# A change to a kernel

A Trainium2 kernel in raw Bass. Each change is traced through the code before it is run; then its result is given, and at the end why.

## The inputs

From the reference program:

~~~python
kernel_name = 'mk_macaron_d1_jaxref_r8_beb9ea'
_drawn_inputs = setup_inputs
def setup_inputs(seed: int=0):
    np.random.seed(seed)
    _w = jnp.asarray
    def _L0_attn_setup():
        import jax, jax.numpy as jnp
        import numpy as np
        D_MODEL = 128
        N_HEAD = 16
        HEAD_DIM = D_MODEL // N_HEAD
        EPS = 1e-06
        B, T = (4, 128)
        def _eml(x, agg, eps=EPS):
            return jnp.log(jnp.abs(x) + eps) - jnp.log(agg + eps)
        def _split_heads(t):
            b, s, _ = t.shape
            return t.reshape(b, s, N_HEAD, HEAD_DIM).transpose(0, 2, 1, 3)
        key = jax.random.key(seed)
        k0, k1, k2, k3 = jax.random.split(key, 4)
        x = jax.random.normal(k0, (B, T, D_MODEL), dtype=jnp.float32)
        bound = 0.1 / np.sqrt(D_MODEL)
        w_qkv = jax.random.uniform(k1, (3 * D_MODEL, D_MODEL), jnp.float32, -bound, bound)
        w_ky = jax.random.uniform(k2, (D_MODEL, D_MODEL), jnp.float32, -bound, bound)
        w_proj = jax.random.uniform(k3, (D_MODEL, D_MODEL), jnp.float32, -bound, bound)
        return {'x': x, 'w_qkv': w_qkv, 'w_ky': w_ky, 'w_proj': w_proj}
    _L0_attn_in = _L0_attn_setup()
    def _L0_ffn_setup():
        import jax, jax.numpy as jnp
        import numpy as np
        S, N, D, F, E = (256, 8, 128, 512, 8)
        STD = 0.02
        key = jax.random.key(seed)
        ks = jax.random.split(key, 5)
        x = jax.random.normal(ks[0], (S, N, D), dtype=jnp.float32)
        Wg = jax.random.normal(ks[1], (E, D), dtype=jnp.float32) * STD
        W1 = jax.random.normal(ks[2], (E, F, D), dtype=jnp.float32) * STD
        b1 = jnp.zeros((E, F), dtype=jnp.float32)
        W2 = jax.random.normal(ks[3], (E, D, F), dtype=jnp.float32) * STD
        b2 = jnp.zeros((E, D), dtype=jnp.float32)
        return {'x': x, 'Wg': Wg, 'W1': W1, 'b1': b1, 'W2': W2, 'b2': b2}
    _L0_ffn_in = _L0_ffn_setup()
    _d = {'L0_attn_x': _L0_attn_in['x'], 'L0_attn_w_qkv': _L0_attn_in['w_qkv'], 'L0_attn_w_ky': _L0_attn_in['w_ky'], 'L0_attn_w_proj': _L0_attn_in['w_proj'], 'L0_ffn_Wg': _L0_ffn_in['Wg'], 'L0_ffn_W1': _L0_ffn_in['W1'], 'L0_ffn_b1': _L0_ffn_in['b1'], 'L0_ffn_W2': _L0_ffn_in['W2'], 'L0_ffn_b2': _L0_ffn_in['b2']}
    _x0 = _d['L0_attn_x']
    _d['L0_attn_x'] = jax.random.normal(jax.random.fold_in(jax.random.key(seed), 1), (4, 512, 128), dtype=_x0.dtype)
    del _x0
    return _d
def setup_inputs(seed=0):
    import zlib
    import numpy as np
    out = dict(_drawn_inputs(seed))
    spreads = {'L0_ffn_b1': (0.0, 0.8), 'L0_ffn_b2': (0.0, 0.457)}
    factors = {'L0_attn_w_qkv': 8.0,
     'L0_attn_w_ky': 8.0,
     'L0_attn_w_proj': 8.0,
     'L0_ffn_Wg': 2.965,
     'L0_ffn_W1': 5.925,
     'L0_ffn_W2': 5.367}
    for name, (base, spread) in spreads.items():
        noise = np.random.default_rng([zlib.crc32(name.encode()), seed]).standard_normal(out[name].shape)
        drawn = base * np.exp(spread * noise) if base else spread * noise
        out[name] = jnp.asarray(drawn.astype(out[name].dtype))
    for name, factor in factors.items():
        out[name] = (out[name] * factor).astype(out[name].dtype)
    return out
~~~

## The kernel

This version passes the check below. Parts that the changes do not touch are left out, as marked.

~~~python
import numpy as np
import concourse.bass as bass
from concourse import mybir
from contextlib import ExitStack
P = 128
NT = 16
NB, TB = 4, 4
SEQ = TB * P
E, F = 8, 512
FC = F // P
W1_W = F + FC
RING = 4
FETCHED, FASTER = 4, 7
NS = NT + E - 1
H, HD = 16, 8
HP = H // 2
TERMS = 3
Q_TERMS = (0, 0, 1, 1, 0, 2, 1, 2)
K_TERMS = (0, 1, 0, 1, 2, 0, 2, 1)
PRODUCTS = len(Q_TERMS)
KROWS = HD * PRODUCTS
# ... lines 22 to 24 left out
SCALE = float(1.0 / np.sqrt(HD))
# ... lines 26 to 28 left out
STEPS = NB * HP
LAG = HP + 4
# ... lines 31 to 39 left out
QUAD = 32
PJ_BANK = 4
SLOTS = (slice(0, 2), slice(2, 4), slice(4, 6))
TWO_SLOTS = LAG
AV_BANK = 6
QV_BANK = 6
WEIGH_TILES = (0, 1, 3, 2)
AO_COL = 256
J_OFF = {0: 0, 3: 512, 1: 640, 2: 1024}
HEAD_W = 1280
STACK_DMAS = 16 * PRODUCTS
A_AT = HP - 1
R_AT = A_AT + 1
Q_AT = R_AT + 1
C_AT = LAG + HP - 1
V_AT = C_AT + 1
N_AT = LAG + HP + 1
T_AT = N_AT + 1
P_AT = T_AT + 1
X_AT = P_AT + 1
END_STEP = (NB - 1) * HP + X_AT + 2
LN_PARTS = ((0, 0, 2), (0, 2, 4), (1, 0, 1), (1, 1, 4), (2, 0, 3), (2, 3, 4))
PROJECTIONS = ((0, 0), (1, 0), (2, 0), (0, 1), (1, 1), (2, 1), (0, 2), (0, 3), (1, 2), (1, 3), (2, 2), (2, 3))
STACKS = ((0, 1), (1, 2), (2, 3), (3, 4), (4, 5), (5, 6), (6, 8), (8, 10), (10, 12))
FIRST_PROJECTIONS = 3
FIRST_ROWS = 2
# ... lines 66 to 71 stand in the diff
TURN_BANK = ((0, 1, 0, 1), (0, 1, 0, 7), (7, 7, 0, 1))
def part_no(r, i):
    return r * len(ROUTE_TILES[0]) + i + 1
def leaving(v):
    return v - 3 if v % 2 == 1 and 0 <= v - 3 < STEPS else None
def fills_before(s):
    return 3 * min(s, STEPS) + 3 * max(0, min(s - LAG, STEPS))
def a_fill(s, g):
    return fills_before(s) + (2 * g + 1 if s >= LAG else g)
def b_fill(v, g):
    return fills_before(v + LAG) + (2 * g if v + LAG < STEPS else g)
FILLS = [(kind, s - (LAG if kind else 0), g) for s in range(STEPS + LAG) for g in range(3)
         for kind in (1, 0) if 0 <= s - (LAG if kind else 0) < STEPS]
# ... lines 85 to 91 stand in the diff
    return 8 * min(s, LAG) + 2 * max(s - LAG, 0)
def directs_before(s):
# ... lines 94 to 106 stand in the diff
    ds = bass.ds
    ctx = ExitStack()
    with ctx:
        def sb(name, shape, dt=f32):
            return ctx.enter_context(nc.sbuf_tensor(name, shape, dt))
        def sem(name):
            return ctx.enter_context(nc.semaphore(name))
        X = sb("X", [P, NT, P])
        R1 = sb("R1", [P, 8192])
        W1 = R1[:, 0:RING * W1_W].rearrange("p (r n) -> p r n", r=RING)
        W2 = R1[:, RING * W1_W:RING * W1_W + E * F]
        XN2 = R1[:, 0:2048].rearrange("p (n d) -> p n d", n=NT)
        XNT2 = R1[:, 2048:4096]
        REM = R1[:, 4096:5120].rearrange("p (r n) -> p r n", r=2)
        WB = R1[:, 0:5120].rearrange("p (r n) -> p r n", r=2)
        QP3 = R1[:, 5120:5888].bitcast(bf16).rearrange("p (t n) -> p t n", t=TERMS)
        AOT = R1[:, 5888:6400]
        AO = R1[:, 6400:6976].rearrange("p (i h c) -> p i h c", i=TB, h=H)
        NUM = R1[:, 6976:7488].rearrange("p (i h c) -> p i h c", i=TB, h=H)
        OT = R1[:, 7488:8000]
        QREM = OT
        stats = R1[:, 8000:8096].rearrange("p (n s) -> p n s", n=NT)
        mv = R1[:, 8096:8128].rearrange("p (n s) -> p n s", n=NT)
# ... lines 130 to 140 left out
        TC = R3[:, 20992:20992 + NT * TERMS * NS // 2].bitcast(bf16)\
# ... lines 142 to 144 left out
        RH = R3[:, 22528:23552].bitcast(bf16).rearrange("p (n r) -> p n r", n=NT)
# ... lines 146 to 148 left out
        HT = R3[:, 8960:9984].rearrange("p (r n) -> p r n", r=2)
# ... lines 150 to 166 left out
        QT = sb("QT", [P, NT, P])
        VF = sb("V", [P, NT * H * (HD + 1) + QUAD])
        V = VF[:, 0:NT * H * (HD + 1)].rearrange("p (n h c) -> p n h c", n=NT, h=H)
# ... lines 170 to 197 left out
        agg = sb("agg", [P, TB, 2, STEPS])
# ... lines 199 to 204 left out
        PS = ctx.enter_context(nc.psum_tensor("PS", [P, 8, 512], f32))
# ... lines 206 to 272 left out
        s_qps = sem("scaled_q_stacked")
# ... lines 274 to 276 left out
        s_mag = sem("magnitudes_of_act_ready")
# ... lines 278 to 282 left out
        s_aot = sem("av_out_of_psum")
        s_aotp = sem("av_transposed")
        s_ao = sem("av_copied")
# ... lines 286 to 320 left out
        def _(sp):
# ... lines 322 to 369 left out
            def scaled_q_stack(b):
                if b == 1:
                    sp.wait_ge(s_stk[6], STACK_DMAS)
                if b >= 2:
                    sp.wait_ge(s_pb, 6 * HP * (b - 1))
                for term, ready in enumerate((s_qhi, s_qmid, s_qlo)):
                    sp.wait_ge(ready, b + 1)
                    for t in rows_of(Q_TERMS, term):
                        sp.dma_start(QPS[stack_rows(t), (b + 1) % 2, :, :], QP3[:, term, :])\
                            .then_inc(s_qps, 16)
# ... lines 380 to 400 left out
            sp.wait_ge(s_pb, 6 * STEPS)
# ... lines 402 to 405 left out
            sp.wait_ge(s_aotp, STEPS // 2)
# ... lines 407 to 416 left out
        def _(pool):
# ... lines 418 to 490 left out
            def fetch_in_slot(r, t):
# ... lines 492 to 494 left out
                elif t < FASTER:
                    pool.wait_ge(s_up, r * NS + t - FETCHED)
                elif k == 0:
                    pool.wait_ge(s_y, r * NS + 3 * n + 1)
                elif k == 1:
                    pool.wait_ge(s_vx, r * NT + 3 * n + 4)
                elif k == 2:
# ... lines 502 to 526 left out
            for m in range(2):
                pool.tensor_copy(WH[:, m, :].rearrange("p (half r q) -> p half r q", half=2, r=2 * HD),
                                 WA[:, WCOL[m], :].rearrange("p (r half q) -> p half r q", half=2, r=2 * HD))\
# ... lines 530 to 547 left out
            def scale_q(b):
# ... lines 549 to 551 left out
                for i in range(TB):
                    q = QT[:, b * TB + i, :].rearrange("p (par d pair) -> p par d pair", par=2, d=HD)
                    r = spread(t4[:, i * H:(i + 1) * H].rearrange(
                        "p (par o pair) -> p par o pair", par=2, o=1), 2, HD)
                    pool.tensor_tensor(q, q, r, ALU.mult).then_inc(s_qsc, 1)
            def query_part(b, part):
                t0, t4, s_, u_, p_, den = (rt[:, j, :] for j in range(6))
                if part == 0:
# ... lines 560 to 564 left out
                link(pool.tensor_scalar(p_, p_, (1.0 / 5.0, 1.0 / 3.0, 1.0)[part - 1], None, ALU.add))
                if part == 3:
                    link(pool.tensor_tensor(p_, p_, s_, ALU.mult))
                    pool.tensor_scalar(ckf(b), p_, 2.0, None, ALU.mult).then_inc(s_ck, 1)
            def value_sums(b):
                if b == 0:
                    for i in (2, 3, 8):
                        pool.wait_ge(s_stk[i], STACK_DMAS)
# ... lines 573 to 575 left out
                of = [V[:, b * TB + i, :, 0:HD] for i in range(3)]
# ... lines 577 to 591 left out
            def scaled_q_terms(b):
                pool.wait_ge(s_qrem, b + 1)
                if b:
                    pool.wait_ge(s_qps, STACK_DMAS * b)
# ... lines 596 to 598 left out
            def normalise(b):
# ... lines 600 to 602 left out
                pool.wait_ge(s_ao, HP * (b + 1))
                if b == NB - 1:
                    pool.tensor_tensor(numf, numf, aof[:, :, 0:HD], ALU.add).then_inc(s_sum, 1)
                    return
                den = rt[:, 5, :]
                pool.tensor_tensor(den, den, aof[:, :, HD], ALU.add).then_inc(s_den, 1)
                link(pool.tensor_tensor(numf, numf, aof[:, :, 0:HD], ALU.add))
                pool.wait_ge(s_drec, b + 1)
                pool.tensor_tensor(numf, numf, spread(den.rearrange("p (n o) -> p n o", o=1), 2, HD),
# ... lines 612 to 621 left out
                    pattern = [[0, 2], [-1, P]]
                pool.affine_select(out=diagonal, in_=diagonal, compare_op=ALU.is_ge, fill=0.0, base=0,
                                   pattern=pattern, channel_multiplier=1).then_inc(s_clip, 1)
            def lower_triangle(v):
                pool.wait_ge(s_ln, 2 * v + 2)
                diagonal = weights(v)[:, :, J_OFF[2]:J_OFF[2] + P]
                pool.affine_select(out=diagonal, in_=diagonal, compare_op=ALU.is_ge, fill=0.0, base=0,
                                   pattern=[[0, 2], [1, P]], channel_multiplier=-1).then_inc(s_low, 1)
            def terms(s):
                m = s - 1 + FIRST_PROJECTIONS
                if s == 1:
                    second_term(2)
                    third_term(2)
                if 0 < s < A_AT:
                    second_term(m)
                    third_term(m)
                elif s == A_AT:
                    second_term(m)
                elif s == R_AT:
                    third_term(m - 1)
                    second_term(m)
                elif s == Q_AT:
                    third_term(m - 1)
# ... lines 645 to 651 stand in the diff
                    if at == (R_AT if b else A_AT):
                        agg_sums(b)
                    if at == R_AT and not LAG <= s < STEPS:
                        scale_q(b)
                    if at == Q_AT + (b in MIDDLE):
                        scaled_q_terms(b)
                    if at == (C_AT - 4 if b else C_AT - 5):
                        value_sums(b)
                    if at == V_AT:
                        key_counts(b)
                    if at == N_AT and s >= STEPS:
                        normalise(b)
                terms(s)
                for b in range(NB):
                    at = s - b * HP
                    if b in MIDDLE:
                        if at in (Q_AT + 2, Q_AT + 3, Q_AT + 4, Q_AT + 6):
                            query_part(b, min(at - Q_AT - 2, QUERY_PARTS - 1))
                    elif at == Q_AT:
                        for part in range(QUERY_PARTS):
                            query_part(b, part)
                if LAG <= s < STEPS:
                    for g in DIRECT:
# ... lines 675 to 682 left out
            pool.wait_ge(s_pa, TB * STEPS)
# ... lines 684 to 688 left out
        def _(act):
# ... lines 690 to 693 left out
            def deviations(part):
                _, b0, b1 = LN_PARTS[part]
                act.wait_ge(s_var, part + 1)
# ... lines 697 to 708 left out
            def gelu(r, s, k):
                act.wait_ge(s_up, s + (r * NS + 1))
                for c in range(FC):
                    if c == 0 and (not isinstance(s, int) or s >= 2):
                        act.wait_ge(s_dn, s + (r * NS - 1))
                    last = act.activation(HT[:, k % 2, c * P:(c + 1) * P],
                                          PS[:, k % 2, c * P:(c + 1) * P], ACT.Gelu,
                                          bias=W1[:, k, F + c:F + c + 1])
                last.then_inc(s_h, 1)
# ... lines 718 to 746 left out
            def first_term(m):
                u, c = m // 2, m % 2
                act.wait_ge(s_pj, m + 1)
                if u == 4:
                    for i in range(2):
                        act.wait_ge(s_stk0[i], STACK_DMAS)
                        act.wait_ge(s_stk[i], STACK_DMAS)
                if u == 5:
                    for i in (2, 3):
                        act.wait_ge(s_stk[i], STACK_DMAS)
# ... lines 757 to 785 left out
            def after(s):
                if s == 0:
                    for t in range(FIRST_ROWS):
                        q_rows(t)
                    first_term(2)
                if s == 2:
                    copy_xnt(1, 3, 4, XNT2)
                if s + FIRST_PROJECTIONS < len(PROJECTIONS):
                    first_term(s + FIRST_PROJECTIONS)
                if FIRST_ROWS <= s < NT // 2:
                    q_rows(s)
                if not LAG <= s < STEPS - 1:
                    late(s)
            def late(s):
                for b in range(NB):
                    if s == b * HP + T_AT:
                        act.wait_ge(s_ot, b + 1)
                        act.wait_ge(s_qlo, min(b + 2, NB))
                        act.activation(OT, PS[:, 7, :], ACT.Copy).then_inc(s_otc, 1)
            def exponentials(s, g):
                act.wait_ge(s_read, dve_reads(a_fill(s, g)))
                for i, at in Y_TILES[g]:
                    for par in range(2):
                        e = CL[g][:, par, at:at + (i + 1) * P]
                        act.activation(e, e, ACT.Exp, scale=SCALE,
                                       accum_out=aggf[:, ds(s + (2 * i + par) * STEPS, 1)])\
# ... lines 812 to 818 stand in the diff
            def direct_exponentials(s, g):
                act.wait_ge(s_pa, 6 * s + 2 * (g + 1))
                if s == LAG:
                    act.wait_ge(s_e, exps_before(LAG))
                else:
                    act.wait_ge(s_asum, directs_before(s - 1) + g)
                act.activation(CL[g][:, :, :], PS[:, SLOTS[slot(a_fill(s, g))], 0:Y_N[g]], ACT.Exp, scale=SCALE)\
                    .then_inc(s_exq, 1)
            def magnitudes(v):
                act.wait_ge(s_pb, 6 * v + 6)
                if v < 3:
                    act.wait_ge(s_read, dve_reads(b_fill(v, 0)))
                else:
                    act.wait_ge(s_av, TB * ((v - 3) // 2) + 4)
                act.activation(weights(v)[:, :, 2 * SEQ:HEAD_W], PS[:, SLOTS[slot(b_fill(v, 2))], 0:SEG_N[2]],
                               ACT.Abs).then_inc(s_mag, 1)
            def scaled_q(b):
                act.wait_ge(s_qt, b + 1)
                act.wait_ge(s_qps, STACK_DMAS * b)
                act.activation(QP3[:, 0, :], PS[:, 7, :], ACT.Copy).then_inc(s_qhi, 1)
            def av_out(v):
                act.wait_ge(s_av, TB * (v // 2 + 1))
                if v == 0:
                    act.wait_ge(s_stk[7], STACK_DMAS)
                else:
                    act.wait_ge(s_aotp, v // 2)
                act.activation(AOT, PS[:, AV_BANK, :], ACT.Copy).then_inc(s_aot, 1)
            for s in range(END_STEP):
                v = s - LAG
                if LAG <= s < STEPS:
                    for b in MIDDLE:
                        if s - b * HP == Q_AT + 1:
                            scaled_q(b)
                    if leaving(v) is not None:
                        av_out(leaving(v))
                    if v:
                        logs(v - 1, 1)
                    logs(v, 0)
                    if s > LAG:
                        late(s - 1)
                    direct_exponentials(s, 1)
                    exponentials(s, 0)
                    magnitudes(v)
                    direct_exponentials(s, 2)
                else:
                    if s > STEPS and leaving(v) is not None:
                        av_out(leaving(v))
                    if 1 <= v <= STEPS:
# ... lines 867 to 872 stand in the diff
                after(s)
                for b in range(2):
                    if s == TURN_AT[b]:
                        copy_xnt(2, b, b + 1, XNT1)
                if s == TURN_AT[2] + 1:
                    copy_xnt(2, 2, 3, XNT1)
                if s == LN_EARLY:
                    deviations(4)
                if s == LN_EARLY + 1:
                    normal_rows(0, 6, 3)
            copy_xnt(2, 3, 4, XNT1)
            deviations(5)
            tables(EXP_AND_LN)
            normal_rows(6, 12, 3)
            normal_rows(12, 16, 4)
            ffn(1)
        @block.vector
        def _(dve):
            done = [0]
            def mark(ins, times=1):
                done[0] += times
                ins.then_inc(s_dve, 1)
            def settle():
# ... lines 896 to 899 left out
            def moments(b):
                for n in range(b * TB, (b + 1) * TB):
                    mark(dve.bn_stats(stats[:, n, :], X[:, n, :]))
                settle()
                for n in range(b * TB, (b + 1) * TB):
                    mark(dve.bn_aggr(mv[:, n, :], stats[:, n, :]))
            def variance(part):
                _, b0, b1 = LN_PARTS[part]
# ... lines 908 to 910 left out
            def inverse(part):
                k, b0, b1 = LN_PARTS[part]
                var, std, inv, tmp = (lnt[:, j, b0 * TB:b1 * TB] for j in range(4))
                dve.wait_ge(s_std, part + 1)
# ... lines 915 to 922 left out
            def deviation(part):
                variance(part)
                inverse(part)
            def normal_rows(part, xn):
                _, b0, b1 = LN_PARTS[part]
# ... lines 928 to 930 left out
            def layer_norm(part, xn):
                deviation(part)
                normal_rows(part, xn)
# ... lines 934 to 941 left out
            def of_part(bank, n0, n1):
                return PS[:, bank, n0 * E:n1 * E].rearrange("p (n e) -> p n e", n=n1 - n0)
            def route_scores(r, i):
                n0, n1 = ROUTE_TILES[r][i]
                n, part = n1 - n0, part_no(r, i)
# ... lines 947 to 951 left out
                dve.wait_ge(s_sc, part)
                link(dve.reduce_max(mx_, scores, axis=AX))
                dve.tensor_tensor(sh_, scores, over_e(mx_), ALU.subtract).then_inc(s_sh, 1)
                dve.wait_ge(s_sh, part)
# ... lines 956 to 961 left out
            def route_ranks(r, i):
# ... lines 963 to 966 left out
                link(dve.tensor_tensor(posm_, of_part(RANK_BANKS[r][i], n0, n1), oh_, ALU.mult))
                link(dve.reduce_sum(posf[:, n0:n1], posm_, axis=AX))
            def slot_map(r):
                count = PS[:, RANK_BANKS[r][-1], NT * E:NT * E + E]
# ... lines 971 to 1046 left out
            def reloaded(b):
                dve.wait_ge(s_xg[b], 16)
                moments(b)
            def loaded(b):
                dve.wait_ge(s_x[b], 16)
                moments(b)
# ... lines 1053 to 1073 left out
            def v_rows(t):
                dve.wait_ge(s_qc, t + 1)
                for k in range(2):
                    dve.tensor_copy(V[:, 2 * t + k, :, 0:HD],
# ... lines 1078 to 1095 left out
            def clip_scores(s, g):
# ... lines 1097 to 1100 left out
                mask = MA[:, Y_MASK[g]:Y_MASK[g] + n].rearrange("p (o n) -> p o n", o=1)
                dve.scalar_tensor_tensor(
                    out=CL[g][:, :, :], in0=PS[:, SLOTS[slot(a_fill(s, g))], 0:n], scalar=-CLIP,
                    in1=spread(mask, 1, 2), op0=ALU.max, op1=ALU.min).then_inc(s_read, 1)
            def abs_scores(v, g):
                n, at = SEG_N[g], 512 * g
                dve.wait_ge(s_pb, 6 * v + 2 * (g + 1))
                if v == 2 and g == 0:
                    for i in (2, 3, 4, 5, 8):
                        dve.wait_ge(s_stk[i], STACK_DMAS)
                elif v >= 3:
                    dve.wait_ge(s_av, TB * ((v - 3) // 2) + (1, 3, 4)[g])
                mask = MB[:, SEG_MASK[g]:SEG_MASK[g] + n].rearrange("p (o n) -> p o n", o=1)
                dve.tensor_tensor(
                    weights(v)[:, :, at:at + n].bitcast(i32),
                    PS[:, SLOTS[slot(b_fill(v, g))], 0:n].bitcast(i32),
                    spread(mask, 1, 2), ALU.bitwise_and).then_inc(s_read, 1)
            def direct_sums(s, g):
                dve.wait_ge(s_clip, directs_before(s) + g)
                for i, at in Y_TILES[g]:
                    last = dve.reduce_sum(agg[:, i, :, s:s + 1].rearrange("p r o -> p (r o)"),
                                          CL[g][:, :, at:at + (i + 1) * P], axis=AX)
                last.then_inc(s_asum, 1)
# ... lines 1124 to 1135 stand in the diff
                dve.wait_ge(s_ck, b + 1)
                if b:
                    dve.wait_ge(s_ot, b)
                dve.tensor_tensor(NUM.rearrange("p i h c -> p (i h) c"),
# ... lines 1140 to 1149 stand in the diff
            def after(s):
                for b in range(NB):
                    at = s - b * HP
                    if at == R_AT:
                        dve.wait_ge(s_apre, b + 1)
                        dve.reciprocal(rt[:, 0:2, :], rt[:, 0:2, :]).then_inc(s_arec, 1)
                    if at == Q_AT and b not in MIDDLE:
                        scaled_q_terms(b)
                m = s - 1 + FIRST_PROJECTIONS
                if s == 1:
                    remainder(2)
                    dve.wait_ge(s_c, 9)
                    for t in range(FIRST_ROWS):
                        v_rows(t)
                if s and m < len(PROJECTIONS):
                    remainder(m)
                if FIRST_ROWS < s <= NT // 2:
                    v_rows(s - 1)
                for b in range(NB):
                    at = s - b * HP
                    if at == V_AT:
                        v_prefix(b)
                    if b == NB - 1 and at == N_AT:
                        dve.wait_ge(s_dpre, 1)
                        dve.wait_ge(s_ao, HP * NB)
                        den = rt[:, 5, :]
                        link(dve.tensor_tensor(den, den, AO.rearrange("p i h c -> p (i h) c")[:, :, HD],
                                               ALU.add))
                        dve.reciprocal(den, den).then_inc(s_drec, 1)
                        numf = NUM.rearrange("p i h c -> p (i h) c")
                        dve.wait_ge(s_sum, 1)
                        dve.wait_ge(s_drec, NB)
# ... lines 1182 to 1187 stand in the diff
                xb = X[:, b * TB:(b + 1) * TB, :]
                dve.tensor_tensor(xb, PS[:, 7, :].rearrange("p (n d) -> p n d", n=TB), xb,
                                  ALU.add).then_inc(s_xr, 1)
                dve.wait_ge(s_xr, b + 1)
            def den_reciprocal(b):
                dve.wait_ge(s_den, b + 1)
                dve.reciprocal(rt[:, 5, :], rt[:, 5, :]).then_inc(s_drec, 1)
            def full_step(s):
                v = s - LAG
                abs_scores(v, 0)
                for b in MIDDLE:
                    if s - b * HP == Q_AT + 1:
                        scaled_q_terms(b)
                if v:
                    direct_sums(s - 1, 1)
                for b in range(NB - 1):
                    if s - b * HP == N_AT + 1:
                        den_reciprocal(b)
                if v and s % HP == 0:
                    direct_sums(s - 1, 2)
                clip_scores(s, 0)
                between(s, 0)
                abs_scores(v, 1)
                if v and s % HP:
                    direct_sums(s - 1, 2)
                between(s, 1)
                if leaving(v) is not None:
                    heads_out(leaving(v))
                after(s)
            def between(s, g):
                for b in range(NB):
# ... lines 1219 to 1229 stand in the diff
                    dve.wait_ge(s_lo, 12)
                if LAG <= s < STEPS:
                    full_step(s)
                    continue
                if s == STEPS:
# ... lines 1235 to 1241 stand in the diff
                    if s < STEPS:
                        clip_scores(s, g)
                    between(s, g)
                after(s)
                if s == LN_EARLY - 1:
                    variance(4)
                if s == LN_EARLY:
                    inverse(4)
                    route_scores(1, 0)
            variance(5)
            route_ranks(1, 0)
            dve.wait_ge(s_std, 6)
            dve.reciprocal(lnt[:, 2, (NB - 1) * TB:], lnt[:, 1, (NB - 1) * TB:]).then_inc(s_linv, 1)
            route_scores(1, 1)
            route_ranks(1, 1)
            ffn(1)
        @block.tensor
        def _(pe):
            def turn(k, g):
                if k == 0:
                    pe.wait_ge(s_x[g], 16)
                if k == 2:
# ... lines 1264 to 1266 left out
                for j in range(TB):
# ... lines 1268 to 1270 left out
                    last = pe.transpose(PS[:, TURN_BANK[k][g], j * P:(j + 1) * P],
                                        (XN2 if k == 1 else X)[:, n, :], ident[:, :])
                last.then_inc(s_tp, 1)
            def gate(r, i, n0, n1):
                for n in range(n0, n1):
                    if n % TB == 0:
                        pe.wait_ge(s_xnt, 2 * NB * r + n // TB + 1)
                    last = pe.matmul(PS[:, SCORE_BANKS[r][i], n * E:(n + 1) * E], XNT1[:, n * P:(n + 1) * P],
                                     WC[:, :], start=True, stop=True)
                if n1 == ROUTE_TILES[r][i][1]:
                    last.then_inc(s_sc, 1)
            def ranks(r, i):
# ... lines 1283 to 1285 left out
                pe.matmul(PS[:, RANK_BANKS[r][i], n0 * E:end * E], utri[:, :], oh[:, n0:end, :],
                          start=True, stop=False)
                for n in range(end - 1):
                    first = max(n + 1, n0)
                    last = pe.matmul(PS[:, RANK_BANKS[r][i], first * E:end * E], onesb[:, :],
                                     spread(oh[:, n:n + 1, :], 1, end - first), start=False,
                                     stop=n == end - 2)
                last.then_inc(s_rk, 1)
            def idle_products(n, bank=6):
                for _ in range(n):
                    pe.matmul(PS[:, bank, :], onesb[:, :],
                              spread(onesb[:, :].rearrange("p (o n) -> p o n", o=1), 1, TB),
                              start=True, stop=True)
            def slot_tokens(r):
                pe.wait_ge(s_ti, r + 1)
                pe.wait_ge(s_tin, r + 1)
                for k, (n0, n1) in enumerate(ROW_PARTS):
                    pe.wait_ge(s_rh, len(ROW_PARTS) * r + k + 1)
                    for n in range(n0, n1):
                        last = pe.matmul(PS[:, INDEX_BANK, 0:2 * NT], RH[:, n, :],
                                         TI[:, n, :, :].rearrange("p k t -> p (k t)"),
                                         start=k == 0 and n == n0, stop=n == NT - 1)
                last.then_inc(s_ix, 1)
            def slot_coefficients(r):
                pe.wait_ge(s_tc, r + 1)
                for n in range(NT):
                    last = pe.matmul(PS[:, COEF_BANK, 0:TERMS * NS], RH[:, n, :], TC[:, n, :, :],
                                     start=n == 0, stop=n == NT - 1)
                last.then_inc(s_cf, 1)
# ... lines 1315 to 1321 left out
            def up(r, s, e):
# ... lines 1323 to 1327 left out
                for c in range(FC):
                    last = pe.matmul(PS[:, s % 2, c * P:(c + 1) * P],
                                     W1[:, s % RING, c * P:(c + 1) * P],
                                     XT[:, ds(e * (-P) + P * s, P)], start=True, stop=True)
                last.then_inc(s_up, 1)
            def down(r, s, e):
# ... lines 1334 to 1336 left out
                for c in range(FC):
                    last = pe.matmul(PS[:, 6 + s % 2, 0:P], HT[:, s % 2, c * P:(c + 1) * P],
                                     W2[:, ds(e * F + c * P, P)], start=c == 0, stop=c == FC - 1)
                last.then_inc(s_dn, 1)
            def ring_uses(k):
                return len(range(k, NS, RING))
            def ffn(r):
                idle_products((10, 12)[r])
                slot_tokens(r)
                idle_products((20, 14)[r])
# ... lines 1347 to 1384 left out
            def q_v_rows(t):
# ... lines 1386 to 1390 left out
                for k in range(2):
                    n = 2 * t + k
                    last = pe.matmul(PS[:, QV_BANK + t % 2, k * 2 * P:(k + 1) * 2 * P],
                                     XNT2[:, n * P:(n + 1) * P], WA[:, 0:2, :], start=True, stop=True)
                last.then_inc(s_qv, 1)
            pe.wait_ge(s_wa, 16)
            idle_products(44, INDEX_BANK)
            turn(1, 0)
            pe.wait_ge(s_xnt, NB + 1)
            pe.wait_ge(s_wh, 2)
            for m in range(2):
                project(m)
            for t in range(FIRST_ROWS):
                q_v_rows(t)
            project(2)
            for b in range(1, NB - 1):
                turn(1, b)
            pe.wait_ge(s_xnt, 2 * NB - 1)
            pe.wait_ge(s_c, 9)
            def slot_free(n):
                if n == 3 * TWO_SLOTS:
                    pe.wait_ge(s_hi, 12)
                    pe.wait_ge(s_rem, 12)
                elif n >= 2:
                    before = n - (2 if n < 3 * TWO_SLOTS else 3)
                    kind, of, g = FILLS[before]
                    if kind == 0 and direct(of, g):
                        pe.wait_ge(s_exq, directs_before(of) + g)
                    elif kind == 1 and by_act(of, g):
# ... lines 1420 to 1427 stand in the diff
                for i, at in Y_TILES[g]:
                    for par in range(2):
                        rows = slice(64 * par, 64 * par + KROWS)
                        last = pe.matmul(PS[:, SLOTS[slot(n)], :][:, par, at:at + (i + 1) * P],
                                         QS[rows, hp, (b * TB + i) * P:(b * TB + i + 1) * P],
                                         YS[rows, hp, b * SEQ:b * SEQ + (i + 1) * P], start=True, stop=True)
                        if (i, at) == Y_TILES[g][-1]:
                            last.then_inc(s_pa, 1)
            def scores_b(v, g):
                b, hp, n = v // HP, v % HP, b_fill(v, g)
                slot_free(n)
                at = 0
                for j in SEG_J[g]:
                    w = SEQ - j * P
                    for par in range(2):
                        rows = slice(64 * par, 64 * par + KROWS)
                        last = pe.matmul(PS[:, SLOTS[slot(n)], :][:, par, at:at + w],
                                         KS[rows, hp, (b * TB + j) * P:(b * TB + j + 1) * P],
                                         QPS[rows, (b + 1) % 2, hp, j * P:SEQ], start=True, stop=True)
                        if j == SEG_J[g][-1]:
                            last.then_inc(s_pb, 1)
                    at += w
# ... lines 1450 to 1460 stand in the diff
                    for par in range(2):
                        quad = QUAD * (2 * par + u % 2)
                        head = ((b * TB + j) * H + par * HP + u % HP) * (HD + 1)
                        last = pe.matmul(PS[quad:quad + QUAD, AV_BANK, j * P:SEQ],
                                         VF[:, head:head + QUAD],
                                         weights(u)[:, par, J_OFF[j]:J_OFF[j] + SEQ - j * P],
                                         start=piece == 0, stop=piece == TB - 1)
# ... lines 1468 to 1479 stand in the diff
                if part == 0:
                    if b + 1 < NB:
                        pe.wait_ge(s_qrem, b + 2)
                    if b:
                        pe.wait_ge(s_xr, b)
                    if b == NB - 1:
                        pe.wait_ge(s_xnt, 2 * NB + 2)
                    pe.matmul(PS[:, 7, :], tri[:, :], V[:, b * TB:(b + 1) * TB, :, 0:HD], start=True, stop=False)
                else:
                    pe.wait_ge(s_vs, b + 1)
                    pe.matmul(PS[:, 7, P:2 * P], ones[:, :], V[:, b * TB:b * TB + 1, :, 0:HD], start=False, stop=False)
                    pe.matmul(PS[:, 7, 2 * P:SEQ], ones[:, :], VS, start=False, stop=True).then_inc(s_cv, 1)
            def after(s):
                if s != 1 and s + FIRST_PROJECTIONS < len(PROJECTIONS):
                    project(s + FIRST_PROJECTIONS)
                if s == 2:
                    pe.wait_ge(s_qc, 2)
                    pe.wait_ge(s_vc, 4)
                    turn(1, NB - 1)
                if FIRST_ROWS <= s < NT // 2:
                    q_v_rows(s)
                if s == NT // 2 + 1:
                    pe.wait_ge(s_qc, NT // 2)
                    pe.wait_ge(s_vc, NT)
                for b in range(NB):
                    at = s - b * HP
                    if at == Q_AT:
# ... lines 1507 to 1509 left out
                        for i in range(TB):
                            last = pe.transpose(PS[:, 7, i * P:(i + 1) * P], QT[:, b * TB + i, :],
                                                ident[:, :])
                        last.then_inc(s_qt, 1)
                if not LAG <= s < STEPS - 1:
                    late(s)
            def late(s):
                for b in range(NB):
                    at = s - b * HP
                    if at == T_AT:
                        pe.wait_ge(s_num, b + 1)
                        for i in range(TB):
                            last = pe.transpose(PS[:, 7, i * P:(i + 1) * P],
                                                NUM[:, i, :, :].rearrange("p h c -> p (h c)"), ident[:, :])
                        last.then_inc(s_ot, 1)
                    if at == P_AT:
                        pe.wait_ge(s_otc, b + 1)
                        for i in range(TB):
                            last = pe.matmul(PS[:, 7, i * P:(i + 1) * P], OT[:, i * P:(i + 1) * P],
                                             WA[:, 4, :], start=True, stop=True)
                        last.then_inc(s_pr, 1)
            for s in range(END_STEP):
                v = s - LAG
                if s == 0:
                    for i in range(2):
                        pe.wait_ge(s_stk0[i], STACK_DMAS)
                if s == HP // 2:
                    for i in range(2):
                        pe.wait_ge(s_stk[i], STACK_DMAS)
                for i, (m0, _) in enumerate(STACKS):
                    which, b = PROJECTIONS[m0]
                    if i >= 2 and (v if which == 2 else s) == b * HP:
                        pe.wait_ge(s_stk[i], STACK_DMAS)
                if 0 <= v < STEPS and v % HP == 0:
                    pe.wait_ge(s_qps, STACK_DMAS * (v // HP + 1))
                for g in range(3):
                    if g == 2 and s == LN_EARLY:
                        idle_products(3, RANK_BANKS[1][0])
                    if LAG <= s < STEPS:
# ... lines 1549 to 1552 left out
                        if g == 0 and s % 2 == 0 and s > LAG:
# ... lines 1554 to 1563 left out
                    else:
                        if g == 2 and leaving(v) is not None:
                            weighed_t(leaving(v))
                        if 0 <= v < STEPS:
                            scores_b(v, g)
                        if g == 0 and leaving(v) is not None:
                            weigh(leaving(v), 2)
                            weigh(leaving(v), 3)
                        if g == 0 and leaving(v + 1) is not None:
                            weigh(leaving(v + 1), 0)
                        if s == 2 and g == 2:
                            project(1 + FIRST_PROJECTIONS)
                        if s < STEPS:
                            scores_a(s, g)
                        if g == 2 and leaving(v + 1) is not None:
                            weigh(leaving(v + 1), 1)
                    if s % HP == C_AT % HP and 0 <= s - C_AT < STEPS:
                        for k in ((0,), (1,), ())[g]:
                            v_prefix((s - C_AT) // HP, k)
                after(s)
                if s == TURN_AT[0]:
                    pe.wait_ge(s_xr, NB - 1)
                    turn(2, 0)
                if s == TURN_AT[1]:
                    pe.wait_ge(s_xnt, 2 * NB + 1)
                    turn(2, 1)
                if s == TURN_AT[2]:
                    slot_free(fills_before(END_STEP) + 1)
# ... lines 1592 to 1603 stand in the diff
            pe.wait_ge(s_ao, STEPS)
            pe.wait_ge(s_aot, STEPS // 2)
            turn(2, 3)
            idle_products(3)
            gate(1, 1, 12, 16)
            idle_products(5)
            ranks(1, 1)
            ffn(1)
def kernel(L0_attn_x, L0_attn_w_qkv, L0_attn_w_ky, L0_attn_w_proj, L0_ffn_Wg, L0_ffn_W1, L0_ffn_b1,
           L0_ffn_W2, L0_ffn_b2):
    import concourse.bacc as bacc
    from concourse.bass_utils import run_bass_kernel_spmd
    def c(a):
        return np.ascontiguousarray(a)
    wq, wk, wv = np.split(np.asarray(L0_attn_w_qkv), 3, axis=0)
    def by_channel(w):
        return np.transpose(np.asarray(w).reshape(HP, 2, HD, P), (1, 2, 0, 3)).reshape(P, P).T
    def by_head(w):
        return np.transpose(np.asarray(w).reshape(HP, 2, HD, P), (1, 0, 2, 3)).reshape(P, P).T
    proj = np.transpose(np.asarray(L0_attn_w_proj).reshape(P, HP, 2, HD), (2, 1, 3, 0)).reshape(P, P)
    wattn = np.stack([by_channel(wq), by_head(wv), by_channel(L0_attn_w_ky), by_channel(wk), proj], 1)
    arrays = {
        "x": c(np.asarray(L0_attn_x).reshape(NT * P, P)),
# ... lines 1627 to 1640 left out
~~~

## The check

Each version is built for the chip and then run in the instruction-level simulator with its race detector on. The run must end, and the outputs must be finite and agree with the reference within bounds. A version can fail by a data race, a semaphore race, a deadlock, NaN or inf, wrong values, a read of memory that it has not written, or a refusal by the build. The simulator fills memory that was never written with NaN and refuses most reads of bytes that still belong to an earlier tile.

## Change 1, to the kernel above

~~~diff
--- before.py
+++ after.py
@@ -66,6 +66,8 @@
 LN_EARLY = (NB - 1) * HP + N_AT
 TURN_AT = ((NB - 1) * HP + Q_AT + 8, (NB - 1) * HP + Q_AT + 9, STEPS + LAG - 1, (NB - 1) * HP + X_AT)
 MIDDLE = (1, 2)
+MOMENTS_AT = (STEPS + 4, STEPS + 6)
+ROUNDED = (1, 2, 3)
 ROUTE_TILES = ((0, 8), (8, 16)), ((0, 8), (8, 16))
 SCORE_BANKS, RANK_BANKS, INDEX_BANK, COEF_BANK = ((2, 3), (3, 2)), ((4, 5), (5, 4)), 2, 3
 ROW_PARTS = ((0, 6), (6, 12), (12, 16))
@@ -85,7 +87,7 @@
 def direct(s, g):
     return s >= LAG and g in DIRECT
 def by_act(v, g):
-    return v + LAG < STEPS and g == 2
+    return g == 2
 def dve_reads(n):
     return sum(not (by_act if kind else direct)(s, g) for kind, s, g in FILLS[:n + 1])
 def exps_before(s):
@@ -94,13 +96,6 @@
     return len(DIRECT) * max(s - LAG, 0)
 def slot(n):
     return n % 2 if n < 3 * TWO_SLOTS else (n + 2) % 3
-def ao_fill(v):
-    return b_fill(v, 2) if v < STEPS else fills_before(v + LAG)
-def ao_shared(v):
-    return v + 3 + LAG >= STEPS
-def ao_bank(v):
-    return 2 * slot(ao_fill(v + 3)) if ao_shared(v) else AV_BANK
-HEADS_IN = {ao_fill(v + 3): v + 2 for v in range(0, STEPS, 2) if ao_shared(v)}
 def build(nc, x_in, wattn_in, wg_in, w1_in, w2_in, b2_in, out):
     f32, bf16, u32, i32 = mybir.dt.float32, mybir.dt.bfloat16, mybir.dt.uint32, mybir.dt.int32
     ALU, ACT, AX = mybir.AluOpType, mybir.ActivationFunctionType, mybir.AxisListType.X
@@ -645,7 +640,7 @@
                     second_term(m)
                     third_term(m)
             for s in range(END_STEP):
-                if 0 < s - LAG <= STEPS - LAG:
+                if 0 < s - LAG <= STEPS:
                     lower_triangle(s - LAG - 1)
                 for b in range(NB):
                     at = s - b * HP
@@ -812,7 +807,7 @@
                             .then_inc(s_e, 1)
             def logs(v, part):
                 act.wait_ge(s_read, dve_reads(b_fill(v, (0, 2)[part])))
-                if part == 1 and by_act(v, 2):
+                if part == 1:
                     act.wait_ge(s_mag, v + 1)
                 w = weights(v)[:, :, (0, SEQ)[part]:(SEQ, HEAD_W)[part]]
                 act.activation(w, w, ACT.Ln, bias=1.0, scale=1.0).then_inc(s_ln, 1)
@@ -867,6 +862,9 @@
                         logs(v - 1, 1)
                     if 0 <= v < STEPS:
                         logs(v, 0)
+                        magnitudes(v)
+                    if s == (NB - 1) * HP + Q_AT:
+                        scaled_q(NB - 1)
                 if s < LAG:
                     for g in range(3):
                         exponentials(s, g)
@@ -1124,12 +1122,11 @@
             def heads_out(v):
                 dve.wait_ge(s_aotp, v // 2 + 1)
                 w = 2 * (HD + 1)
-                bank = ao_bank(v)
                 for par in range(2):
                     at = v % HP * (HD + 1) + par * HP * (HD + 1)
                     dve.tensor_copy(
                         AO.rearrange("p i h c -> p i (h c)")[:, :, at:at + w],
-                        PS[:, bank, AO_COL:AO_COL + TB * 2 * w].rearrange("p (i r) -> p i r", i=TB)
+                        PS[:, AV_BANK, AO_COL:AO_COL + TB * 2 * w].rearrange("p (i r) -> p i r", i=TB)
                         [:, :, par * w:(par + 1) * w]).then_inc(s_ao, 1)
             def v_prefix(b):
                 dve.wait_ge(s_cv, b + 1)
@@ -1140,10 +1137,8 @@
                                   PS[:, 7, :].rearrange("p (h c) -> p h c", c=HD),
                                   over_e(ckf(b), HD), ALU.mult).then_inc(s_vp, 1)
             def scaled_q_terms(b):
-                if b not in MIDDLE:
+                if b not in ROUNDED:
                     dve.wait_ge(s_qt, b + 1)
-                    if b:
-                        dve.wait_ge(s_qps, STACK_DMAS * b)
                     dve.tensor_copy(QP3[:, 0, :], PS[:, 7, :]).then_inc(s_qhi, 1)
                 dve.wait_ge(s_qhi, b + 1)
                 dve.tensor_tensor(QREM, PS[:, 7, :], QP3[:, 0, :], ALU.subtract).then_inc(s_qrem, 1)
@@ -1182,6 +1177,9 @@
                         dve.tensor_tensor(numf, numf, over_e(den, HD), ALU.mult).then_inc(s_num, 1)
                     if b and at == X_AT:
                         residual(b)
+                        if b >= len(MOMENTS_AT):
+                            moments(b)
+                    if b < len(MOMENTS_AT) and s == MOMENTS_AT[b]:
                         moments(b)
             def residual(b):
                 dve.wait_ge(s_pr, b + 1)
@@ -1219,11 +1217,8 @@
                     at = s - b * HP
                     if g == 0 and at == N_AT + 1 and b < NB - 1 and s >= STEPS:
                         den_reciprocal(b)
-                    if b == 0 and at == X_AT + 1:
-                        if g == 0:
-                            residual(b)
-                        if g == 1:
-                            moments(b)
+                    if b == 0 and at == X_AT + 1 and g == 0:
+                        residual(b)
             for s in range(END_STEP):
                 v = s - LAG
                 if v == 1:
@@ -1235,7 +1230,7 @@
                     direct_sums(s - 1, 1)
                     direct_sums(s - 1, 2)
                 for g in range(3):
-                    if 0 <= v < STEPS:
+                    if 0 <= v < STEPS and not by_act(v, g):
                         abs_scores(v, g)
                     if g == 2 and leaving(v) is not None:
                         heads_out(leaving(v))
@@ -1420,8 +1415,6 @@
                         pe.wait_ge(s_mag, of + 1)
                     else:
                         pe.wait_ge(s_read, dve_reads(before))
-                    if n - 3 in HEADS_IN:
-                        pe.wait_ge(s_ao, HEADS_IN[n - 3])
             def scores_a(s, g):
                 b, hp, n = s // HP, s % HP, a_fill(s, g)
                 slot_free(n)
@@ -1450,11 +1443,9 @@
             def weigh(v, piece):
                 j = WEIGH_TILES[piece]
                 pe.wait_ge(s_ln, 2 * v + (3 if piece == 0 else 4))
-                if j == 2 and by_act(v, 2):
+                if j == 2:
                     pe.wait_ge(s_low, v + 2)
-                if piece == 0 and v and ao_shared(v - 2):
-                    pe.wait_ge(s_aot, v // 2)
-                elif piece == 0 and v:
+                if piece == 0 and v:
                     pe.wait_ge(s_ao, v)
                 b = v // HP
                 for u in (v, v + 1):
@@ -1468,12 +1459,10 @@
                 last.then_inc(s_av, 1)
             def weighed_t(v):
                 pe.wait_ge(s_aot, v // 2 + 1)
-                if ao_shared(v):
-                    slot_free(ao_fill(v + 3))
                 used = ident[:, :].rearrange("p (q r) -> p q r", r=QUAD)[:, :, 0:HD + 1]
                 for i in range(TB):
                     at = AO_COL + i * 4 * (HD + 1)
-                    last = pe.matmul(PS[:, ao_bank(v), at:at + 4 * (HD + 1)],
+                    last = pe.matmul(PS[:, AV_BANK, at:at + 4 * (HD + 1)],
                                      AOT[:, i * P:(i + 1) * P], used, start=True, stop=True)
                 last.then_inc(s_aotp, 1)
             def v_prefix(b, part):
@@ -1592,12 +1581,13 @@
                     turn(2, 2)
                 if s == LN_EARLY - 1:
                     pe.wait_ge(s_read, dve_reads(fills_before(END_STEP) - 1))
+                    pe.wait_ge(s_mag, STEPS)
                     gate(1, 0, 0, 2)
                 if s == LN_EARLY:
                     gate(1, 0, 2, 8)
-                    idle_products(6)
+                    idle_products(6, RANK_BANKS[1][0])
                 if s == LN_EARLY + 1:
-                    idle_products(3)
+                    idle_products(3, RANK_BANKS[1][0])
                 if s == LN_EARLY + 2:
                     ranks(1, 0)
                     gate(1, 1, 8, 12)
~~~

### Trace

1. Hunks in order.
 - Constants: `MOMENTS_AT` = (36, 38), `ROUNDED` = (1, 2, 3).
 - `by_act` becomes `g == 2` for every v (`s_read`, `s_mag` counts).
 - `ao_fill`, `ao_shared`, `ao_bank`, `HEADS_IN` go.
 - Pool: `lower_triangle` for s = 13..44, formerly 13..32 (`s_low`).
 - ACT: `logs` part 1 always waits `s_mag`; the tail branch gains `magnitudes(v)` and `scaled_q(3)` at s = 33 (bank 7, QP3).
 - DVE: `heads_out` reads bank 6; `scaled_q_terms(3)` no longer copies; `moments(0)` and `moments(1)` move; the tail skips `abs_scores(v, 2)`.
 - PE: `slot_free` loses the `HEADS_IN` wait; `weigh` always takes `s_low` for j = 2 and `s_ao` for piece 0; `weighed_t` writes bank 6; an `s_mag` wait precedes `gate(1, 0, 0, 2)`; two idle bursts move to bank 5.

2. Constants: HP 8, LAG 12, STEPS 32, Q_AT 9, C_AT 19, N_AT 21, T_AT 22, X_AT 24, END_STEP 50, LN_EARLY 45. The tail is s = 32..49, v = 20..37. For v < 20 the old `by_act` was already `g == 2`, so only v = 20..31 change.

3. Counts of `s_mag` and `s_read`. `magnitudes` runs for v = 0..19 in full steps and 20..31 in the tail, one increment each: 32. Tail fills are n = 156 + 3(v-20) + g. `slot_free(n)` looks at n-3, that is (v-1, g). For g = 2 it waits `s_mag` >= v, from `magnitudes(v-1)` one step earlier on ACT. For g = 0 and 1 it waits `s_read`, and `dve_reads` drops exactly the reads DVE no longer makes through `not by_act(v, g)`. At n = 156..158 the predecessors are 153..155, from s = 31, whose classification is unchanged. The counts agree.

4. Can `magnitudes(v)` stall ACT in a cycle? At s = 33, v = 21, ACT does `av_out(18)`, `logs(20, 1)`, `logs(21, 0)`, `magnitudes(21)`. The last waits `s_pb` >= 132 and `s_av` >= 4*9+4 = 40. PE at that step: `scores_b(21, 0)`, `weigh(18, 2)`, `weigh(18, 3)` (reaching `s_av` 40), then `scores_b(21, 1)`, `weighed_t(18)`, `scores_b(21, 2)`. `weigh(18, 2)` needs `s_ln` 40, given by `logs(19, 1)` at ACT step 32; `weigh(18, 3)` also needs `s_low` 20, given by Pool at s = 32. `weighed_t(18)` needs `s_aot` 10, from `av_out(18)`, which ACT issues before `magnitudes(21)`. No cycle. Last trip v = 31: `s_av` 60 comes from `weigh(28, 3)` at g 0 of step 43. This also orders the overwrite of the weights used three steps earlier.

5. Is the unmasked Abs tile corrected? Columns 1024..1279 are j = 2, matching SEG_N[2] = 256 by `J_OFF`. `logs(v, 1)` turns them into ln(1+x); `lower_triangle(v)` waits `s_ln` >= 2v+2, which is that log, and zeroes the wrong half of the diagonal. `weigh` with j = 2 waits `s_low` >= v+2, covering both members of the pair. The last, `weigh(30, 3)` at s = 45, needs 32: Pool's v = 31 at s = 44. Masking is complete. Abs reads PSUM on ACT with an SBUF output, the same instruction form as in the full steps.

6. Pool blocking. At s = 33 Pool runs `lower_triangle(20)`, needing `logs(20, 1)`, then `scaled_q_terms(3)`, needing `s_qrem` 4. ACT issues `logs(20, 1)` before `scaled_q(3)`. At s = 37 `normalise(2)` waits `s_ao` 24, from `heads_out(22)` at s = 37; `weigh(22, 3)` needs `s_low` 24, posted by Pool at s = 36. At s = 45 `normalise(3)` waits `s_ao` 32, needing `s_low` 32, posted at s = 44. All arrive earlier in Pool's order.

7. Bank 6 with heads and AV together. `weigh(v, 0)` restarts columns 0..511, while `weighed_t` fills 256..399. Can a restart clobber unread heads? `weigh(20, 0)` at s = 34 waits `s_ao` 20; `heads_out(18)` at s = 33 brings it from 18 to 20. Can `weighed_t` overwrite AV sums before they are copied? It waits `s_aot` >= v//2+1, from the bank 6 copy itself. ACT, PE and DVE accesses to bank 6 are thus chained: av, aot, aotp, ao. The Trainium skill (PSUM page) makes simultaneous access to a bank and quadrant an error; every pair here is semaphore ordered.

8. Does removing the `HEADS_IN` wait leave a score slot unprotected? Heads no longer sit in slots, so the slot's only reader is the one `slot_free` awaits. AO itself: `heads_out(24)` at s = 39 follows `weighed_t(24)`, issued after PE's `s_num` 3 wait at s = 38, so Pool's reads of AO for block 2 are finished.

9. `scaled_q(3)`. It waits `s_qt` 4 and `s_qps` 384, so the earlier stack DMAs have read QP3. PE transposes at the end of step 33 and needs nothing ACT issues later. DVE waits `s_qhi` 4 before reading bank 7, so ACT and DVE do not collide. The deleted DVE `s_qps` wait is implied through `s_qhi`; b = 0 never had one. `s_qhi` gets one increment per b, DVE then ACT three times, each ordered after the previous by `s_qps`. PE's next write to bank 7, `v_prefix(2, 0)` at s = 35, waits `s_qrem` 4, which follows both reads.

10. Moments. `residual(0)` is at s = 25 and `residual(1)` at 32, each ending in a wait on `s_xr`. `moments(0)` at 36 and `moments(1)` at 38 read the finished X; `moments(2)` stays at 40, `moments(3)` at 48. `variance(4)`, blocks 0..2, is at s = 44, later than all three. The `settle` lines are left out, but `done` counts in emission order, and that order still holds producers before consumers.

11. End-phase banks. The final g slots are 2, 0, 1, so g 2 sits in banks 2 and 3. `gate(1, 0, 0, 2)` writes bank 3 at s = 44: its last reader is `magnitudes(31)`, covered by the new `s_mag` >= 32. `gate(1, 1, 8, 12)` in bank 2 follows. `turn(2, 2)` uses bank 0 after `slot_free(193)`, whose predecessor 190 is (31, 1), a DVE read. Idle products at s = 45 would overwrite bank 6 while `heads_out(30)` reads it; those at s = 45 and 46 now go to bank 5, last read by `abs_scores(31, 0)`, covered by the `s_read` wait. `ranks(1, 0)` restarts bank 5 afterwards. The default-bank bursts after the loop follow `s_ao` >= 32.

12. Forecast: no fault found. The riskiest new access is `gate` in bank 3 against ACT's last Abs read, closed by `pe.wait_ge(s_mag, STEPS)`; next are the heads in bank 6, closed by `pe.wait_ge(s_ao, v)`. The residual doubt lies in left-out waits, such as `weights` and the memory reused at the tail. A pass is expected.

Verdict before the run: it passes the check (chance of passing: 88 in 100).

### Result

The version passed the check. It also gave the right result on a Trainium2 chip.

## Why change 1 passed

A near version failed with a data race:

~~~text
PsumBankConflict: PSUM bank conflict (core 0): DVE READ(PS) and the earlier PE WRITE(PS) both use PSUM bank 6, partitions 0-31, and nothing orders them: the earlier instruction is PE instruction #1321 and engine DVE is only synchronized with PE instructions through #1309.
Prior Instruction I-7678 :  PE Matmult out=[dt.float32@PS_set+3072:[[4096, 128], [1, 512]]] in=[dt.bfloat16@onesb_set:[[128, 128], [0, 4], [1, 128]], dt.bfloat16@onesb_set:[[128, 128], [1, 128]]] start_tensor_calc=True stop_tensor_calc=True tile_size=(128, 128) tile_position=(0, 0) 
[cut]
~~~

From that version to this one:

~~~diff
--- before.py
+++ after.py
@@ -1586,7 +1586,7 @@
                 if s == LN_EARLY:
                     gate(1, 0, 2, 8)
-                    idle_products(6)
+                    idle_products(6, RANK_BANKS[1][0])
                 if s == LN_EARLY + 1:
-                    idle_products(3)
+                    idle_products(3, RANK_BANKS[1][0])
                 if s == LN_EARLY + 2:
                     ranks(1, 0)
~~~

The easiest place to break was PSUM bank 6 at the end of the step loop. After this change `weighed_t` always writes the transposed heads into `PS[:, AV_BANK, ...]`, and `heads_out` reads them there, with `AV_BANK = 6`. The last pair, v = 30, leaves at s = 45, which is `LN_EARLY`. After that step's `weighed_t(30)`, PE issues idle products, whose default is `bank=6`, and no wait on `s_ao` stands between the two; the last one before them, in `weigh(30, 0)`, asks only for 30. The next such wait, `pe.wait_ge(s_ao, STEPS)`, follows the loop.

The near version kept `idle_products(6)` and `idle_products(3)`. Its message names a PE matmul of `onesb` into bank 6 and a DVE read there, with DVE synchronized with PE only through #1309 while the write is #1321. The reader is likely `heads_out(30)`.

This version passes `RANK_BANKS[1][0]`, which is 5. The last score fill in banks 4 and 5 is n = 189, read by `abs_scores(31, 0)`, and `pe.wait_ge(s_read, dve_reads(fills_before(END_STEP) - 1))` orders that read before the idle products. `ranks(1, 0)` then starts bank 5 again with `start=True`. The rule, that unordered accesses by two engines to one bank and quadrant conflict, comes from the message and the Trainium skill's PSUM page.

The trace in hindsight. The forecast was right. Step 11 decided it: it saw that idle products in bank 6 would meet `heads_out(30)`, and closed bank 5 with the `s_read` wait. Step 7 had ordered the rest of bank 6 through `s_av`, `s_aot`, `s_aotp` and `s_ao`. Recounting gives 192 fills, final slots 2, 0, 1, `s_av` 40 and 60, and `s_ao` 20 and 32, as written. Step 8 rests in part on the left-out line after Pool's last multiply in `normalise`, which should post `s_num`; step 10 rests on the left-out body of `settle`. The pass settles for the simulator step 12's doubt about left-out waits, and the reported chip run gave the right result.

To carry over. When a change moves a late result back into a fixed PSUM bank, check every filler matmul whose default bank is that one, and find the wait that orders it after the last read of the bank it does write.
